# Layer-normalised multi-head attention followed by a routed expert feed-forward layer

A Trainium2 kernel in raw Bass, and a series of changes to it. Each change is traced through the code, then its result is given.

The attention part walks 16 batches in pairs: every engine runs the same step list, with a first pair, a `Fori` over the middle pairs and a last pair, and the counts in its waits are scaled by `at`. Query and key projections are split into three parts in `qk_part`, and the sync engine copies six part combinations per side into the stacked operands `qstk` and `kstk`, which alternate by batch. The tensor engine computes scores for row maxima, the negated maxima are copied into two extra `qstk` rows, and transposed scores are exponentiated and multiplied with the values. The expert part walks 32 groups, four per expert, through gather, pick, `h` and `down`, with `picked` and `mixed` alternating by group. Within each part, hand-placed semaphores order the engines, including at the two shared PSUM banks.

## The inputs

The reference program's inputs, by name, type and shape:

~~~text
L0_attn_hidden_states: float32 [16, 512, 256]
L0_attn_q_a: float32 [16, 256, 64]
L0_attn_q_b: float32 [16, 64, 16]
L0_attn_k_a: float32 [16, 256, 64]
L0_attn_k_b: float32 [16, 64, 16]
L0_attn_v_w: float32 [256, 256]
L0_attn_v_b: float32 [256]
L0_attn_o_w: float32 [256, 256]
L0_attn_o_b: float32 [256]
L0_ffn_choice_w: float32 [8, 256]
L0_ffn_w1: float32 [8, 256, 512]
L0_ffn_w2: float32 [8, 512, 256]
~~~

## The kernel

This version passes the check below. Parts that the changes do not touch are left out, as marked.

~~~python
import concourse.bass as bass
from concourse import mybir
from contextlib import ExitStack
B, T, D = 16, 512, 256
H, HD, R = 16, 16, 64
E, F = 8, 512
CAP = T * 2 // E
P = 128
TT, DT, FT = T // P, D // P, F // P
EPS = 1e-5
GH = 4
GB = H // GH
NG = B * GB
UN = 10
TERMS = ((0, 0), (0, 1), (1, 0), (0, 2), (2, 0), (1, 1))
KS = HD * len(TERMS)
SHIFT = 2
NEG = -1e30
GB4 = 4
EG = B // GB4
SCALE = 1.0 / HD ** 0.5
def unit_parts(t, transposed):
    pair, r = divmod(t, 5)
    a, b = 2 * pair, 2 * pair + 1
    parts = [[(a, 3)], [(a, 2), (a, 0)], [(a, 1), (b, 1)], [(b, 3)], [(b, 2), (b, 0)]][r]
    out, col = [], 0
    for h, i in parts:
        out.append((h, 3 - i if transposed else i, col, P * (i + 1)))
        col += P * (i + 1)
    return out
def slot_steps(b, g):
    G = GB * b + g
# ... lines 33 to 97 left out
def epilogue_steps():
    return [("yt", B - 1, 0), ("yt", B - 1, 1), *[("o", B - 1, tt) for tt in range(TT)]]
def pair_steps(i):
    return [s for b in (2 * i, 2 * i + 1) for g in range(GB) for s in slot_steps(b, g)]
def build(nc, x, q_a, q_b, k_a, k_b, v_w, v_b, o_w, o_b, choice_w, w1, w2, out):
    fp32, f32r, bf16 = mybir.dt.float32, mybir.dt.float32r, mybir.dt.bfloat16
    i32, u32 = mybir.dt.int32, mybir.dt.uint32
    ALU, ACT, AX = mybir.AluOpType, mybir.ActivationFunctionType, mybir.AxisListType
    PAIRS = B // 2
# ... lines 107 to 110 left out
    U_PAIR, S_PAIR = 48, 16
# ... lines 112 to 118 left out
    xn_dram = nc.dram_tensor("xn_rows", (B * T, D), fp32, kind="Internal").ap()
    xn_v = xn_dram.rearrange("(b t p) d -> b p t d", b=B, p=P)
    ctx = ExitStack()
    with ctx:
        def sem(name):
            return ctx.enter_context(nc.semaphore(name))
        def keep(name, shape, dt):
            return ctx.enter_context(nc.sbuf_tensor(name, shape, dt))
# ... lines 127 to 129 left out
        banks = [ctx.enter_context(nc.psum_tensor(f"bank{i}", [P, 512], fp32)) for i in range(8)]
        with ExitStack() as mem:
            def sb(name, shape, dt):
                return mem.enter_context(nc.sbuf_tensor(name, shape, dt))
# ... lines 134 to 207 left out
            SCORE, SCORET, Y, SHARED = banks[0:3], banks[3:5], banks[5], banks[6:8]
            FIRST, PER_PAIR = UN * 3, UN * GB * 2
            def score_bank(u):
                return (u if u < FIRST else (u - FIRST) % PER_PAIR) % 3
            def score_back(u):
                return next(d for d in range(1, 6) if score_bank(u - d) == score_bank(u))
            N_CONST = 10
            STACK_DMAS = 16 * 2 * len(TERMS)
            N_WEIGHTS = 16 * 13
            def program(eng, steps_fn):
                same = lambda value, per_pair: value
                steps_fn(prologue_steps() + pair_steps(0), same)
                with eng.Fori(1, PAIRS - 1) as i:
                    steps_fn(pair_steps(1), lambda value, per_pair: i * per_pair + (value - per_pair))
                steps_fn(pair_steps(PAIRS - 1) + epilogue_steps(), same)
            def bank_of(step):
                return unit_of[step] % 2
            def filled(step, at):
                return at(unit_of[step] // 2 + 1, U_PAIR // 2)
            def emptied(step, at):
                return at(unit_of[step] // 2 + 1, U_PAIR // 2)
            def split(step, at):
                return at(split_of[step] + 1, S_PAIR)
            block = mem.enter_context(nc.Block())
            @block.sync
            def _(sp):
                def steps(todo, at):
                    for step in todo:
# ... lines 236 to 239 left out
                                sp.sem_inc(sp_past, 1)
                            sp.dma_start(xln[:], x_v[at(n, 2)]).then_inc(x_in, 16)
                        elif kind == "lnapply":
                            sp.wait_ge(xn_done, at(n + 1, 2))
                            sp.sem_inc(sp_past, 1)
                            sp.dma_start(xn_v[at(n, 2)], xn[:]).then_inc(xn_stored, 16)
                        elif kind == "mid" and k % 2 == 1:
                            if n >= 2 and k == 1:
                                sp.wait_ge(scoret_ready, at(UN * GB * (n - 1), 8 * UN))
                                sp.sem_inc(sp_past, 1)
                            sp.wait_ge(lo_done, at(GB * n + k + 1, 2 * GB))
                            side = k // 2
                            stk = (qstk, kstk)[side][n % 2]
                            for t, term in enumerate(TERMS):
                                sp.dma_start(stk[HD * t:HD * t + HD, :, :],
                                             qk_part[term[side]][:, 2 * side:2 * side + 2, :]).then_inc(stacked[n % 2], 16)
                        elif kind == "maxt":
                            sp.wait_ge(shared_done[bank_of(step)], emptied(step, at))
                            sp.sem_inc(sp_past, 1)
                            b, g = divmod(n, GB)
                            for s in range(SHIFT):
                                sp.dma_start(qstk[b % 2][KS + s:KS + s + 1, GH * g:GH * g + GH, :],
                                             maxrow[n % 2][GH * s:GH * s + GH, :]).then_inc(max_in[n % 2], 16)
                        elif kind == "xres":
                            if n >= 1:
                                sp.wait_ge(out_stored, at(16 * n, 32))
                                sp.sem_inc(sp_past, 1)
                            sp.dma_start(xres[:], x_v[at(n, 2)]).then_inc(xres_in, 16)
                        elif kind == "o" and k == TT - 1:
                            sp.wait_ge(shared_done[bank_of(step)], emptied(step, at))
                            sp.sem_inc(sp_past, 1)
                            sp.wait_ge(shared_done[bank_of(("o", n, TT - 2))], emptied(("o", n, TT - 2), at))
                            sp.sem_inc(sp_past, 1)
                            sp.dma_start(out_v[at(n, 2)], xres[:]).then_inc(out_stored, 16)
# ... lines 274 to 277 left out
            def _(pool):
# ... lines 279 to 283 left out
                nc.gpsimd.memset(eps[:], EPS).then_inc(consts, 1)
                pool.wait_ge(zeroed, 4)
                nc.gpsimd.affine_select(out=ident[:], in_=ident[:], compare_op=ALU.not_equal, fill=1.0, base=0,
                                        pattern=[[-1, P]], channel_multiplier=1).then_inc(consts, 1)
# ... lines 288 to 293 left out
                for u in range(2):
                    nc.gpsimd.memset(vaug[u][:, :, :, HD:2 * HD], 1.0).then_inc(consts, 1)
                pool.wait_ge(consts, N_CONST - 2)
                nc.gpsimd.memset(kstk[0][KS:KS + SHIFT, :, :], 1.0).then_inc(consts, 1)
                nc.gpsimd.memset(kstk[1][KS:KS + SHIFT, :, :], 1.0).then_inc(consts, 1)
                def steps(todo, at):
                    for step in todo:
                        kind, n, k = step
                        if kind == "lnstat" and k == 1:
                            pool.wait_ge(mv_done, at(n + 1, 2))
                            if n >= 1:
                                pool.wait_ge(xn_done, at(n, 2))
                            nc.gpsimd.tensor_tensor(vareps[:], meanvar[:, :, 1], eps[:], ALU.add).then_inc(vareps_done, 1)
                            pool.wait_ge(vareps_done, at(n + 1, 2))
                            nc.gpsimd.tensor_tensor(rstd[:], vareps[:], mhalf[:], ALU.pow).then_inc(rstd_done, 1)
                        elif kind == "mid":
                            pool.wait_ge(mid_done, at(GB * n + k + 1, 2 * GB))
                            if n >= 1:
                                pool.wait_ge(stacked[(n - 1) % 2], at(STACK_DMAS * ((n - 1) // 2 + 1), STACK_DMAS))
                            nc.gpsimd.tensor_tensor(qk_part[2][:, k, :], rest[k % 2][:], qk_part[1][:, k, :],
                                                    ALU.subtract).then_inc(lo_done, 1)
                        elif kind == "xres":
                            pool.wait_ge(xres_in, at(16 * (n + 1), 32))
                            if n == 0:
                                pool.wait_ge(weights_in, N_WEIGHTS)
                            nc.gpsimd.tensor_tensor(xres[:], xres[:], ob_all[:].unsqueeze(1).to_broadcast([P, TT, D]),
                                                    ALU.add).then_inc(xres_done, 1)
                program(pool, steps)
            @block.scalar
            def _(act):
# ... lines 324 to 338 left out
                def steps(todo, at):
                    for step in todo:
# ... lines 341 to 343 left out
                        if kind == "foldt":
                            act.wait_ge(shared_ready[p], filled(step, at))
                            nc.scalar.activation(fold_t[k], src[:], ACT.Copy).then_inc(shared_done[p], 1)
                        elif kind == "fold":
                            act.wait_ge(shared_ready[p], filled(step, at))
                            w, dt = divmod(n, DT)
                            nc.scalar.activation(
                                wqk_hi[:, dt, D * w:D * w + D].rearrange("p (m j h) -> p m h j", m=2, h=8),
                                src[:, 0:D].rearrange("p (h m j) -> p m h j", m=2, h=8), ACT.Copy).then_inc(hi_done, 1)
                        elif kind == "wv":
                            act.wait_ge(shared_ready[p], filled(step, at))
                            nc.scalar.activation(wv_hi[:, n, :], src[:, 0:D + E], ACT.Copy).then_inc(hi_done, 1)
                        elif kind == "wo":
                            act.wait_ge(shared_ready[p], filled(step, at))
                            nc.scalar.activation(wo_hi[:, n, :], src[:, 0:D], ACT.Copy).then_inc(hi_done, 1)
                        elif kind == "xt":
                            act.wait_ge(shared_ready[p], filled(step, at))
                            nc.scalar.activation(xt_hi[:, k, :], src[:], ACT.Copy).then_inc(hi_done, 1)
                        elif kind == "yt":
                            act.wait_ge(shared_ready[p], filled(step, at))
                            nc.scalar.activation(yt_hi[:, k, :], src[:], ACT.Copy).then_inc(hi_done, 1)
                        elif kind == "qk":
                            act.wait_ge(shared_ready[p], filled(step, at))
                            if n >= 1 and k == 0:
                                act.wait_ge(stacked[(n - 1) % 2], at(STACK_DMAS * ((n - 1) // 2 + 1), STACK_DMAS))
                            nc.scalar.activation(qk_part[0][:, k, :], src[:], ACT.Copy).then_inc(hi_done, 1)
                        elif kind == "mid":
                            qk = ("qk", n, k)
                            act.wait_ge(shared_done[bank_of(qk)], emptied(qk, at))
                            nc.scalar.activation(qk_part[1][:, k, :], rest[k % 2][:], ACT.Copy).then_inc(mid_done, 1)
                        elif kind == "v":
                            act.wait_ge(shared_ready[p], filled(step, at))
                            nc.scalar.activation(logits[:, k, at(n, 2), :], src[:, D:D + E], ACT.Copy).then_inc(logit_done, 1)
                        elif kind == "maxt":
                            act.wait_ge(shared_ready[p], filled(step, at))
                            if n >= 2:
                                act.wait_ge(max_in[n % 2], at(32 * (n // 2), 128))
                            nc.scalar.activation(maxrow[n % 2][:], src[:].bitcast(bf16)[0:2 * GH, 0:T], ACT.Copy)\
                                .then_inc(shared_done[p], 1)
                        elif kind == "scoret":
                            act.wait_ge(scoret_ready, at(UN * n + k + 1, 8 * UN))
                            if k == 0 and n >= 2:
                                act.wait_ge(pv_ready, at(n - 1, 8))
                            nc.scalar.activation(probs[n % 2][:, 512 * k:512 * k + 512], SCORET[k % 2][:], ACT.Exp,
                                                 scale=SCALE).then_inc(exp_done, 1)
                        elif kind == "pv" and k == TT - 1:
                            act.wait_ge(pv_ready, at(n + 1, 8))
                            nc.scalar.activation(yraw[n % 2][:], Y[:], ACT.Copy).then_inc(yraw_done, 1)
                program(act, steps)
            @block.vector
            def _(dve):
                nc.vector.memset(foldb, 0.0).then_inc(foldb_zero, 1)
                def take_low(step, at, low, whole, high):
                    p = bank_of(step)
                    dve.wait_ge(hi_done, split(step, at))
                    nc.vector.tensor_tensor(low, whole, high, ALU.subtract).then_inc(shared_done[p], 1)
                def steps(todo, at):
                    for step in todo:
# ... lines 402 to 415 left out
                        elif kind == "lnapply":
                            dve.wait_ge(rstd_done, at(n + 1, 2))
                            if n >= 1:
                                dve.wait_ge(xn_stored, at(16 * n, 32))
                                prev = ("xt", n - 1, 1)
                                dve.wait_ge(shared_ready[bank_of(prev)], filled(prev, at))
                            for tt in range(TT):
                                last = nc.vector.tensor_scalar(xn[:, tt, :], xln[:, tt, :], meanvar[:, tt, 0:1],
                                                               rstd[:, tt:tt + 1], ALU.subtract, ALU.mult)
                            last.then_inc(xn_done, 1)
                        elif kind == "fold":
                            w, dt = divmod(n, DT)
                            view = "p (m j h) -> p m h j"
                            take_low(step, at, wqk_lo[:, dt, D * w:D * w + D].rearrange(view, m=2, h=8),
                                     src[:, 0:D].rearrange("p (h m j) -> p m h j", m=2, h=8),
                                     wqk_hi[:, dt, D * w:D * w + D].rearrange(view, m=2, h=8))
                        elif kind == "wv":
                            take_low(step, at, wv_lo[:, n, :], src[:, 0:D + E], wv_hi[:, n, :])
                        elif kind == "wo":
                            take_low(step, at, wo_lo[:, n, :], src[:, 0:D], wo_hi[:, n, :])
                        elif kind == "xt":
# ... lines 437 to 443 left out
                        elif kind == "v":
                            dve.wait_ge(logit_done, at(4 * n + k + 1, 8))
                            nc.vector.tensor_tensor(vaug[n % 2][:, k, :, 0:HD],
                                                    src[:, 0:D].rearrange("p (h j) -> p h j", h=H),
                                                    vb_all[:].rearrange("p (h j) -> p h j", h=H), ALU.add)\
                                .then_inc(shared_done[p], 1)
                        elif kind == "score":
                            u = UN * n + k
# ... lines 452 to 463 left out
                            if k == UN - 1:
                                if n >= 2:
                                    prev = ("maxt", n - 2, 0)
                                    dve.wait_ge(shared_ready[bank_of(prev)], filled(prev, at))
                                dve.wait_ge(score_done, at(u + 1, 8 * UN))
                                nc.vector.tensor_scalar(negmax[n % 2][:, :, 0, :], rowmax[n % 2][:], -1.0, None, ALU.mult)\
                                    .then_inc(neghi_done, 1)
                                dve.wait_ge(neghi_done, at(n + 1, 8))
                                nc.vector.scalar_tensor_tensor(out=negmax[n % 2][:, :, 1, :], in0=rowmax[n % 2][:],
                                                               scalar=-1.0, in1=negmax[n % 2][:, :, 0, :],
                                                               op0=ALU.mult, op1=ALU.subtract).then_inc(negmax_done, 1)
                        elif kind == "ytr":
                            dve.wait_ge(shared_ready[p], filled(step, at))
                            y4 = src[:].rearrange("p (q h c) -> p q h c", q=TT, h=GH)
                            if n >= 1:
                                prev = ("ytr", n - 1, 0)
                                dve.wait_ge(shared_done[bank_of(prev)], emptied(prev, at))
                            nc.vector.reciprocal(rden[:], y4[:, :, :, HD]).then_inc(rden_done, 1)
                            dve.wait_ge(rden_done, at(n + 1, 8))
                            if n % GB == 0 and n >= GB:
                                prev = ("yt", n // GB - 1, 1)
                                dve.wait_ge(shared_ready[bank_of(prev)], filled(prev, at))
                            g = n % GB
                            nc.vector.tensor_tensor(
# ... lines 488 to 497 left out
            def _(pe):
                pe.wait_ge(consts, N_CONST)
                pe.wait_ge(weights_in, N_WEIGHTS)
                def three_passes(dst, left_hi, left_lo, right_hi, right_lo):
                    todo = [(left(dt), right(dt)) for dt in range(DT)
                            for left, right in ((left_hi, right_hi), (left_hi, right_lo), (left_lo, right_hi))]
                    for m, (a, b) in enumerate(todo):
                        last = nc.tensor.matmul(dst, a, b, start=m == 0, stop=m == len(todo) - 1)
                    return last
                def qk_passes(dst, mt, dt):
                    cols = slice(P * mt, P * mt + P)
                    for m, (a, b) in enumerate(((wqk_hi, xt_hi), (wqk_hi, xt_lo), (wqk_lo, xt_hi))):
                        last = nc.tensor.matmul(dst, a[:, dt, cols], b[:, dt, :],
                                                start=dt == 0 and m == 0, stop=dt == DT - 1 and m == 2)
                    return last
                def await_units(step, sources, at):
                    other = [s for s in sources if bank_of(s) != bank_of(step)] if step in unit_of else sources
                    for u in range(2):
                        mine = [s for s in other if bank_of(s) == u]
                        if mine:
                            pe.wait_ge(shared_done[u], emptied(max(mine, key=unit_of.get), at))
                def steps(todo, at):
                    for step in todo:
# ... lines 521 to 523 left out
                        if step in unit_of:
                            p, dst = bank_of(step), SHARED[bank_of(step)]
                            if unit_of[step] >= 2 and kind != "qk":
                                pe.wait_ge(shared_done[p], at(unit_of[step] // 2, U_PAIR // 2))
                        if kind == "foldt":
                            w, dt = divmod(n, DT)
# ... lines 530 to 534 left out
                        elif kind == "fold":
                            await_units(step, [("foldt", n, half) for half in range(2)], at)
                            for c in range(H // 2):
                                last = nc.tensor.matmul(dst[:, 2 * HD * c:2 * HD * c + 2 * HD],
# ... lines 539 to 550 left out
                        elif kind == "xt":
                            pe.wait_ge(xn_done, at(n + 1, 2))
                            for tt in range(TT):
                                last = nc.tensor.transpose(dst[:, P * tt:P * tt + P], xn[:, tt, P * k:P * k + P], ident[:])
# ... lines 555 to 565 left out
                                         lambda dt: wv_hi[:, dt, :], lambda dt: wv_lo[:, dt, :]).then_inc(shared_ready[p], 1)
                        elif kind == "score":
                            u, (b, g) = UN * n + k, divmod(n, GB)
                            if u >= 3:
                                pe.wait_ge(score_done, at(u - score_back(u) + 1, 8 * UN))
                            if g == 0 and k == 0:
                                pe.wait_ge(stacked[b % 2], at(STACK_DMAS * (b // 2 + 1), STACK_DMAS))
                            for h, i, col, width in unit_parts(k, False):
                                last = nc.tensor.matmul(SCORE[score_bank(UN * n + k)][:, col:col + width],
                                                        qstk[b % 2][0:KS, GH * g + h, P * i:P * i + P],
                                                        kstk[b % 2][0:KS, GH * g + h, 0:width], start=True, stop=True)
                            last.then_inc(score_ready, 1)
                        elif kind == "maxt":
                            pe.wait_ge(negmax_done, at(n + 1, 8))
                            for i in range(TT):
                                last = nc.tensor.transpose(dst[:].bitcast(bf16)[0:2 * GH, P * i:P * i + P],
                                                           negmax[n % 2][:, i, :, :].rearrange("p s h -> p (s h)"), ident_bf[:])
                            last.then_inc(shared_ready[p], 1)
                        elif kind == "scoret":
                            u, (b, g) = UN * n + k, divmod(n, GB)
                            if u >= 2:
                                pe.wait_ge(exp_done, at(u - 1, 8 * UN))
                            if k == 0:
                                pe.wait_ge(max_in[n % 2], at(32 * (n // 2 + 1), 128))
                            for h, j, col, width in unit_parts(k, True):
                                nc.tensor.matmul(SCORET[k % 2][:, col:col + width],
# ... lines 592 to 596 left out
                        elif kind == "pv":
                            b, g = divmod(n, GB)
                            if k == 0:
                                pe.wait_ge(exp_done, at(UN * (n + 1), 8 * UN))
                                if g == 0:
                                    await_units(step, [("v", b, tt) for tt in range(TT)], at)
                                if n >= 1:
                                    pe.wait_ge(yraw_done, at(n, 8))
                            where = {(h, j): (512 * t + col, width) for t in range(UN)
                                     for h, j, col, width in unit_parts(t, True)}
# ... lines 607 to 614 left out
                        elif kind == "ytr":
                            pe.wait_ge(yraw_done, at(n + 1, 8))
                            for i in range(TT):
                                last = nc.tensor.transpose(dst[:, P * i:P * i + P], yraw[n % 2][:, P * i:P * i + P], ident[:])
                            last.then_inc(shared_ready[p], 1)
                        elif kind == "yt":
                            await_units(step, [("ytr", GB * n + g, 0) for g in range(GB)], at)
                            for tt in range(TT):
                                last = nc.tensor.transpose(dst[:, P * tt:P * tt + P], ytok[:, tt, P * k:P * k + P], ident[:])
# ... lines 624 to 632 left out
def expert_steps(e):
    out = []
    for grp in range(EG):
        n = EG * e + grp
        out += [("h", n, ft) for ft in range(FT)]
        if grp == EG - 1 and e + 1 < E:
            out.append(("w1", e + 1, 0))
        if n + 1 < E * EG:
            out += [("pick", n + 1, dt) for dt in range(DT)]
        if n + 3 < E * EG:
            out.append(("gather", n + 3, 0))
        out += [("down", n, j) for j in range(GB4 // 2)]
        if grp == EG - 1 and e + 1 < E:
            out.append(("w2", e + 1, 0))
    return out
def experts(nc, sem, ident, logits, banks, xn_dram, out_rows, w1, w2):
    fp32, f32r = mybir.dt.float32, mybir.dt.float32r
    i32, u32 = mybir.dt.int32, mybir.dt.uint32
    ALU, ACT, AX = mybir.AluOpType, mybir.ActivationFunctionType, mybir.AxisListType
    BE = B * E
    assert BE == P and CAP == P
    w1_v = w1.rearrange("e (t p) f -> e p t f", p=P)
    w2_v = w2.rearrange("e (t p) d -> e p t d", p=P)
    start_steps = [("w1", 0, 0), ("w2", 0, 0), ("gather", 0, 0), ("gather", 1, 0),
                   ("pick", 0, 0), ("pick", 0, 1), ("gather", 2, 0)]
    with ExitStack() as mem:
        def sb(name, shape, dt):
            return mem.enter_context(nc.sbuf_tensor(name, shape, dt))
        gate = sb("gate", [P, TT, BE], fp32)
        gsum = sb("gsum", [P, TT * B], fp32)
        ranked = [sb(f"ranked{u}", [P, T], fp32) for u in range(2)]
# ... lines 664 to 673 left out
        w2_raw = sb("w2_raw", [P, FT, D], fp32)
        w1_hi, w1_lo = sb("w1_hi", [P, DT, F], f32r), sb("w1_lo", [P, DT, F], f32r)
        w2_hi, w2_lo = sb("w2_hi", [P, FT, D], f32r), sb("w2_lo", [P, FT, D], f32r)
        picked = [sb(f"picked{u}", [P, GB4, D], fp32) for u in range(2)]
        pt_hi, pt_lo = sb("pt_hi", [P, DT, T], f32r), sb("pt_lo", [P, DT, T], f32r)
        hid = [sb(f"hid{u}", [P, T], fp32) for u in range(2)]
        hid_hi, hid_lo = sb("hid_hi", [P, FT, T], f32r), sb("hid_lo", [P, FT, T], f32r)
        mixed = [sb(f"mixed{u}", [P, GB4, D], fp32) for u in range(2)]
        PICK, UP, DOWN = banks[0:2], banks[2:6], banks[6:8]
        pool_past, sp_past = sem("pool_past2"), sem("sp_past2")
        gate_step = sem("gate_step")
        gate_exp = sem("gate_exp")
        ids = sem("ids")
# ... lines 687 to 697 left out
        def program(eng, steps_fn):
            same = lambda value, per_expert: value
            steps_fn(start_steps + expert_steps(0), same)
            with eng.Fori(1, E - 1) as e:
                steps_fn(expert_steps(1), lambda value, per_expert: e * per_expert + (value - per_expert))
            steps_fn(expert_steps(E - 1), same)
# ... lines 704 to 706 left out
            def steps(todo, at):
                for kind, n, k in todo:
                    if kind == "w1":
                        if n >= 1:
                            sp.wait_ge(w1_done, at(n, 1))
                            sp.sem_inc(sp_past, 1)
                        sp.dma_start(w1_raw[:], w1_v[at(n, 1)]).then_inc(w1_in, 16)
                    elif kind == "w2":
                        if n >= 1:
                            sp.wait_ge(w2_done, at(n, 1))
                            sp.sem_inc(sp_past, 1)
                        sp.dma_start(w2_raw[:], w2_v[at(n, 1)]).then_inc(w2_in, 16)
            def ahead(todo, at):
                steps([(kind, n, k) for kind, n, k in todo if kind in ("w1", "w2")], at)
            program(sp, ahead)
        @block.gpsimd
        def _(pool):
            nc.gpsimd.iota(first_i[0][:], pattern=[[0, 1]], base=0, channel_multiplier=1).then_inc(ids, 1)
            def steps(todo, at):
                for kind, n, k in todo:
                    grp = n % EG
                    if kind == "gather":
                        pool.wait_ge(sel_done, at(n + 1, EG))
                        if n >= 2:
                            pool.wait_ge(pick_ready, at(DT * (n - 1), EG * DT))
                        pool.sem_inc(pool_past, 1)
                        for j in range(GB4):
                            nc.gpsimd.indirect_dma_start(
                                out=picked[n % 2][:, j, :], out_offset=None, in_=xn_dram,
                                in_offset=bass.IndirectOffsetOnAxis(ap=row_sel[grp][:, j, :], axis=0)).then_inc(gathered[grp], 16)
                    elif kind == "down" and k == GB4 // 2 - 1:
                        pool.wait_ge(mixed_done, at((GB4 // 2) * (n + 1), EG * GB4 // 2))
# ... lines 739 to 776 left out
        def _(dve):
            count = [0]
            def then(ins):
                count[0] += 1
                ins.then_inc(gate_step, 1)
                dve.wait_ge(gate_step, count[0])
# ... lines 783 to 808 left out
            def steps(todo, at):
                for kind, n, k in todo:
                    grp = n % EG
                    if kind == "w1":
                        dve.wait_ge(w1_high, at(n + 1, 1))
                        nc.vector.tensor_tensor(w1_lo[:], w1_raw[:], w1_hi[:], ALU.subtract).then_inc(w1_done, 1)
                    elif kind == "w2":
                        dve.wait_ge(w2_high, at(n + 1, 1))
                        nc.vector.tensor_tensor(w2_lo[:], w2_raw[:], w2_hi[:], ALU.subtract).then_inc(w2_done, 1)
                    elif kind == "gather":
                        if n >= EG:
                            dve.wait_ge(added[grp], at(16 * GB4 * (n // EG), 16 * GB4))
                        of = slice(GB4 * grp, GB4 * grp + GB4)
                        e = at(n // EG, 1)
                        nc.vector.tensor_copy(gate_sel[grp][:], gates[:, of, bass.ds(e, 1)])
                        nc.vector.tensor_copy(row_sel[grp][:], rows[:, of, bass.ds(e, 1)]).then_inc(sel_done, 1)
                    elif kind == "pick":
                        dve.wait_ge(pick_hi, at(DT * n + k + 1, DT * EG))
                        nc.vector.tensor_tensor(pt_lo[:, k, :], PICK[k][:], pt_hi[:, k, :], ALU.subtract).then_inc(pick_done, 1)
                    elif kind == "h":
                        u = FT * n + k
                        dve.wait_ge(silu_done, at(u + 1, FT * EG))
                        nc.vector.tensor_copy(hid_hi[:, k, :], hid[k % 2][:]).then_inc(hid_high, 1)
                        dve.wait_ge(hid_high, at(u + 1, FT * EG))
                        nc.vector.tensor_tensor(hid_lo[:, k, :], hid[k % 2][:], hid_hi[:, k, :], ALU.subtract).then_inc(hid_done, 1)
                    elif kind == "down":
                        u = GB4 // 2 * n + k
                        dve.wait_ge(down_ready, at(u + 1, GB4 // 2 * EG))
                        dve.wait_ge(sel_done, at(n + 1, EG))
                        if n >= 2 and k == 0:
                            dve.wait_ge(added[(n - 2) % EG], at(16 * GB4 * ((n - 2) // EG + 1), 16 * GB4))
                        for t in range(2):
                            j = 2 * k + t
# ... lines 842 to 846 left out
        def _(pe):
            pe.wait_ge(gate_step, 5)
            for tt in range(TT):
                last = nc.tensor.transpose(PICK[0][:, P * tt:P * tt + P], gate[:, tt, :], ident[:])
            last.then_inc(rank_ready, 1)
            pe.wait_ge(gate_step, 8 + 3 * (CAP // 8) - 1 + 2)
            nc.tensor.transpose(PICK[1][:, 0:P], top_row[:], ident[:])
            nc.tensor.transpose(PICK[1][:, P:2 * P], top[:], ident[:]).then_inc(rank_ready, 1)
            pe.wait_ge(gate_step, 8 + 3 * (CAP // 8) - 1 + 4)
            def steps(todo, at):
                for kind, n, k in todo:
                    if kind == "pick":
                        if k == 0:
                            pe.wait_ge(gathered[n % EG], at(16 * GB4 * (n // EG + 1), 16 * GB4))
                        if n >= 1:
                            pe.wait_ge(pick_done, at(DT * (n - 1) + k + 1, DT * EG))
                        for j in range(GB4):
                            last = nc.tensor.transpose(PICK[k][:, P * j:P * j + P], picked[n % 2][:, j, P * k:P * k + P], ident[:])
                        last.then_inc(pick_ready, 1)
                    elif kind == "h":
                        u = FT * n + k
                        if k == 0:
                            pe.wait_ge(pick_done, at(DT * (n + 1), DT * EG))
                            if n % EG == 0:
                                pe.wait_ge(w1_done, at(n // EG + 1, 1))
                        if n >= 1:
                            pe.wait_ge(silu_done, at(u - FT + 1, FT * EG))
                        f = slice(P * k, P * k + P)
                        todo_mm = [(a[:, dt, f], b[:, dt, :]) for dt in range(DT)
# ... lines 876 to 879 left out
                    elif kind == "down":
                        u = GB4 // 2 * n + k
                        if k == 0:
                            pe.wait_ge(hid_done, at(FT * (n + 1), FT * EG))
                            if n % EG == 0:
                                pe.wait_ge(w2_done, at(n // EG + 1, 1))
                        if n >= 1:
                            pe.wait_ge(mixed_done, at(u - 1, GB4 // 2 * EG))
                        for t in range(2):
                            r = slice(P * (2 * k + t), P * (2 * k + t) + P)
                            todo_mm = [(a[:, ft, r], b[:, ft, :]) for ft in range(FT)
                                       for a, b in ((hid_hi, w2_hi), (hid_hi, w2_lo), (hid_lo, w2_hi))]
                            for m, (a, b) in enumerate(todo_mm):
                                last = nc.tensor.matmul(DOWN[k][:, D * t:D * t + D], a, b, start=m == 0, stop=m == len(todo_mm) - 1)
                        last.then_inc(down_ready, 1)
            program(pe, steps)
_INS = ["L0_attn_hidden_states", "L0_attn_q_a", "L0_attn_q_b", "L0_attn_k_a", "L0_attn_k_b", "L0_attn_v_w",
        "L0_attn_v_b", "L0_attn_o_w", "L0_attn_o_b", "L0_ffn_choice_w", "L0_ffn_w1", "L0_ffn_w2"]
def kernel(**inputs):
# ... lines 899 to 903 left out
    for name in _INS:
        a = np.ascontiguousarray(inputs[name])
        arrays[f"in_{name}"] = a
        args.append(nc.dram_tensor(f"in_{name}", a.shape, mybir.dt.from_np(a.dtype), kind="ExternalInput").ap())
    out = nc.dram_tensor("out_rows", (B, T, D), mybir.dt.float32, kind="ExternalOutput").ap()
# ... lines 909 to 912 left out
~~~

## The check

Each version is built for the chip and then run in the instruction-level simulator with its race detector on. The run must end, and the outputs must be finite and agree with the reference within bounds. A version can fail by a data race (a PSUM bank conflict among them), a semaphore race, a deadlock, NaN or inf, wrong values, a read of memory that it has not written, or a refusal by the build. The simulator fills memory that was never written with NaN and refuses most reads of bytes that still belong to an earlier tile.

## Change 1, to the kernel above

~~~diff
--- before.py
+++ after.py
@@ -212,7 +212,6 @@
             def score_back(u):
                 return next(d for d in range(1, 6) if score_bank(u - d) == score_bank(u))
             N_CONST = 10
-            STACK_DMAS = 16 * 2 * len(TERMS)
             N_WEIGHTS = 16 * 13
             def program(eng, steps_fn):
                 same = lambda value, per_pair: value
@@ -243,23 +242,16 @@
                             sp.wait_ge(xn_done, at(n + 1, 2))
                             sp.sem_inc(sp_past, 1)
                             sp.dma_start(xn_v[at(n, 2)], xn[:]).then_inc(xn_stored, 16)
-                        elif kind == "mid" and k % 2 == 1:
-                            if n >= 2 and k == 1:
+                        elif kind == "mid":
+                            if n >= 2 and k == 0:
                                 sp.wait_ge(scoret_ready, at(UN * GB * (n - 1), 8 * UN))
                                 sp.sem_inc(sp_past, 1)
                             sp.wait_ge(lo_done, at(GB * n + k + 1, 2 * GB))
-                            side = k // 2
+                            side, half = divmod(k, 2)
                             stk = (qstk, kstk)[side][n % 2]
                             for t, term in enumerate(TERMS):
-                                sp.dma_start(stk[HD * t:HD * t + HD, :, :],
-                                             qk_part[term[side]][:, 2 * side:2 * side + 2, :]).then_inc(stacked[n % 2], 16)
-                        elif kind == "maxt":
-                            sp.wait_ge(shared_done[bank_of(step)], emptied(step, at))
-                            sp.sem_inc(sp_past, 1)
-                            b, g = divmod(n, GB)
-                            for s in range(SHIFT):
-                                sp.dma_start(qstk[b % 2][KS + s:KS + s + 1, GH * g:GH * g + GH, :],
-                                             maxrow[n % 2][GH * s:GH * s + GH, :]).then_inc(max_in[n % 2], 16)
+                                sp.dma_start(stk[HD * t:HD * t + HD, 8 * half:8 * half + 8, :],
+                                             qk_part[term[side]][:, k, :]).then_inc(stacked[n % 2], 16)
                         elif kind == "xres":
                             if n >= 1:
                                 sp.wait_ge(out_stored, at(16 * n, 32))
@@ -309,7 +301,7 @@
                         elif kind == "mid":
                             pool.wait_ge(mid_done, at(GB * n + k + 1, 2 * GB))
                             if n >= 1:
-                                pool.wait_ge(stacked[(n - 1) % 2], at(STACK_DMAS * ((n - 1) // 2 + 1), STACK_DMAS))
+                                pool.wait_ge(stacked[(n - 1) % 2], at(384 * ((n - 1) // 2 + 1), 384))
                             nc.gpsimd.tensor_tensor(qk_part[2][:, k, :], rest[k % 2][:], qk_part[1][:, k, :],
                                                     ALU.subtract).then_inc(lo_done, 1)
                         elif kind == "xres":
@@ -349,7 +341,7 @@
                             w, dt = divmod(n, DT)
                             nc.scalar.activation(
                                 wqk_hi[:, dt, D * w:D * w + D].rearrange("p (m j h) -> p m h j", m=2, h=8),
-                                src[:, 0:D].rearrange("p (h m j) -> p m h j", m=2, h=8), ACT.Copy).then_inc(hi_done, 1)
+                                src[:, 0:D].rearrange("p (m h j) -> p m h j", m=2, h=8), ACT.Copy).then_inc(hi_done, 1)
                         elif kind == "wv":
                             act.wait_ge(shared_ready[p], filled(step, at))
                             nc.scalar.activation(wv_hi[:, n, :], src[:, 0:D + E], ACT.Copy).then_inc(hi_done, 1)
@@ -365,7 +357,7 @@
                         elif kind == "qk":
                             act.wait_ge(shared_ready[p], filled(step, at))
                             if n >= 1 and k == 0:
-                                act.wait_ge(stacked[(n - 1) % 2], at(STACK_DMAS * ((n - 1) // 2 + 1), STACK_DMAS))
+                                act.wait_ge(stacked[(n - 1) % 2], at(384 * ((n - 1) // 2 + 1), 384))
                             nc.scalar.activation(qk_part[0][:, k, :], src[:], ACT.Copy).then_inc(hi_done, 1)
                         elif kind == "mid":
                             qk = ("qk", n, k)
@@ -380,6 +372,11 @@
                                 act.wait_ge(max_in[n % 2], at(32 * (n // 2), 128))
                             nc.scalar.activation(maxrow[n % 2][:], src[:].bitcast(bf16)[0:2 * GH, 0:T], ACT.Copy)\
                                 .then_inc(shared_done[p], 1)
+                            act.wait_ge(shared_done[p], emptied(step, at))
+                            b, g = divmod(n, GB)
+                            for s in range(SHIFT):
+                                act.dma_start(qstk[b % 2][KS + s:KS + s + 1, GH * g:GH * g + GH, :],
+                                              maxrow[n % 2][GH * s:GH * s + GH, :]).then_inc(max_in[n % 2], 16)
                         elif kind == "scoret":
                             act.wait_ge(scoret_ready, at(UN * n + k + 1, 8 * UN))
                             if k == 0 and n >= 2:
@@ -427,7 +424,7 @@
                             w, dt = divmod(n, DT)
                             view = "p (m j h) -> p m h j"
                             take_low(step, at, wqk_lo[:, dt, D * w:D * w + D].rearrange(view, m=2, h=8),
-                                     src[:, 0:D].rearrange("p (h m j) -> p m h j", m=2, h=8),
+                                     src[:, 0:D].rearrange("p (m h j) -> p m h j", m=2, h=8),
                                      wqk_hi[:, dt, D * w:D * w + D].rearrange(view, m=2, h=8))
                         elif kind == "wv":
                             take_low(step, at, wv_lo[:, n, :], src[:, 0:D + E], wv_hi[:, n, :])
@@ -569,7 +566,7 @@
                             if u >= 3:
                                 pe.wait_ge(score_done, at(u - score_back(u) + 1, 8 * UN))
                             if g == 0 and k == 0:
-                                pe.wait_ge(stacked[b % 2], at(STACK_DMAS * (b // 2 + 1), STACK_DMAS))
+                                pe.wait_ge(stacked[b % 2], at(384 * (b // 2 + 1), 384))
                             for h, i, col, width in unit_parts(k, False):
                                 last = nc.tensor.matmul(SCORE[score_bank(UN * n + k)][:, col:col + width],
                                                         qstk[b % 2][0:KS, GH * g + h, P * i:P * i + P],
~~~

Stacking copies go out per `mid` step with a count of 384, the fold's head order becomes `(m h j)`, and the scalar queue issues the `maxrow` copies. Two things are to be checked: whether the fold order puts each head in the `stk` row that `8 * half` addresses, and whether the `maxrow` copies start only after `maxrow` is written and earlier readers of `qstk` are done.

In the order `(m h j)` the column of `src` is 128m + 16h + j, head 8m + h. Both engines read it so, and both write weight column 128m + 8j + h. The projection therefore puts that head on partition 8j + h of `qk_part[..][:, k, :]`, where `half` is m. The copy spreads 128 partitions over 16 rows and 8 slots, so head 8m + h lands in slot `8 * half` + h. Four `mid` steps of six copies add 4 × 6 × 16 = 384, the new count in every wait.

The activation that writes `maxrow[n % 2]` increments `shared_done[p]`, and `act.wait_ge(shared_done[p], emptied(step, at))` includes that increment. Outside `qk`, whose wait is left out, the tensor engine refills the bank only after earlier units are drained, so the copies follow the write. Overwriting `maxrow` waits for 32 × (n // 2) on `max_in`.

The copies touch rows `KS` and `KS + 1`; score matmuls read `0:KS`. `maxt` of batch b follows its scores, these follow its stacking copies, and these follow `scoret_ready` at 40(b − 1), which covers every `scoret` through batch b − 2.

Verdict: it passes the check.

Result: the version passed the check.

## Change 2, on top of change 1

~~~diff
--- before.py
+++ after.py
@@ -341,7 +341,7 @@
                             w, dt = divmod(n, DT)
                             nc.scalar.activation(
                                 wqk_hi[:, dt, D * w:D * w + D].rearrange("p (m j h) -> p m h j", m=2, h=8),
-                                src[:, 0:D].rearrange("p (m h j) -> p m h j", m=2, h=8), ACT.Copy).then_inc(hi_done, 1)
+                                src[:, 0:D].rearrange("p (h m j) -> p m h j", m=2, h=8), ACT.Copy).then_inc(hi_done, 1)
                         elif kind == "wv":
                             act.wait_ge(shared_ready[p], filled(step, at))
                             nc.scalar.activation(wv_hi[:, n, :], src[:, 0:D + E], ACT.Copy).then_inc(hi_done, 1)
~~~

The scalar engine's fold into `wqk_hi` reads `src` in the order `(h m j)`, while the vector engine's fold into `wqk_lo` stays as it was. Two things are to be checked: whether `wqk_hi` and `wqk_lo` take each element from the same column of `src`, and whether the head order in `wqk_hi` matches the `8 * half` rows of `stk`.

The scalar engine now stores in weight column 128m + 8j + h the value rounded from `src` column 32h + 16m + j, head 2h + m. `take_low` waits on `hi_done`, then fills the same weight column of `wqk_lo` with `src` column 128m + 16h + j, head 8m + h, minus that stored value. The columns differ, so `wqk_lo` is a full-size difference and no longer a remainder. Still, `wqk_hi` plus `wqk_lo` is head 8m + h in every column, up to the rounding of `wqk_lo`.

By itself `wqk_hi` has the order 2h + m, which does not match slot `8 * half` + h. But `qk_passes` accumulates `wqk_hi`·`xt_hi`, `wqk_hi`·`xt_lo` and `wqk_lo`·`xt_hi` in one group. The first and third passes together are the sum of the two weights times `xt_hi`, which is head 8m + h.

The misordered `wqk_hi` is left alone only against `xt_lo`, the small part that rounding to `xt_hi` drops. Partition 8j + h of half m thus carries head 8m + h into its own slot, with an error of rounding size. No wait or count changes.

Verdict: it passes the check.

Result: the version passed the check.

## Change 3, to the kernel above

~~~diff
--- before.py
+++ after.py
@@ -639,12 +639,13 @@
             out.append(("w1", e + 1, 0))
         if n + 1 < E * EG:
             out += [("pick", n + 1, dt) for dt in range(DT)]
-        if n + 3 < E * EG:
-            out.append(("gather", n + 3, 0))
-        out += [("down", n, j) for j in range(GB4 // 2)]
-        if grp == EG - 1 and e + 1 < E:
-            out.append(("w2", e + 1, 0))
-    return out
+        if n + 2 < E * EG:
+            out.append(("gather", n + 2, 0))
+        if n >= 1:
+            out += [("down", n - 1, j) for j in range(GB4 // 2)]
+        if grp == 0 and e >= 1:
+            out.append(("w2", e, 0))
+    return out + [("down", n, j) for j in range(GB4 // 2) if e == E - 1]
 def experts(nc, sem, ident, logits, banks, xn_dram, out_rows, w1, w2):
     fp32, f32r = mybir.dt.float32, mybir.dt.float32r
     i32, u32 = mybir.dt.int32, mybir.dt.uint32
@@ -654,7 +655,7 @@
     w1_v = w1.rearrange("e (t p) f -> e p t f", p=P)
     w2_v = w2.rearrange("e (t p) d -> e p t d", p=P)
     start_steps = [("w1", 0, 0), ("w2", 0, 0), ("gather", 0, 0), ("gather", 1, 0),
-                   ("pick", 0, 0), ("pick", 0, 1), ("gather", 2, 0)]
+                   ("pick", 0, 0), ("pick", 0, 1)]
     with ExitStack() as mem:
         def sb(name, shape, dt):
             return mem.enter_context(nc.sbuf_tensor(name, shape, dt))
@@ -677,7 +678,8 @@
         picked = [sb(f"picked{u}", [P, GB4, D], fp32) for u in range(2)]
         pt_hi, pt_lo = sb("pt_hi", [P, DT, T], f32r), sb("pt_lo", [P, DT, T], f32r)
         hid = [sb(f"hid{u}", [P, T], fp32) for u in range(2)]
-        hid_hi, hid_lo = sb("hid_hi", [P, FT, T], f32r), sb("hid_lo", [P, FT, T], f32r)
+        hid_hi = [sb(f"hid_hi{u}", [P, FT, T], f32r) for u in range(2)]
+        hid_lo = [sb(f"hid_lo{u}", [P, FT, T], f32r) for u in range(2)]
         mixed = [sb(f"mixed{u}", [P, GB4, D], fp32) for u in range(2)]
         PICK, UP, DOWN = banks[0:2], banks[2:6], banks[6:8]
         pool_past, sp_past = sem("pool_past2"), sem("sp_past2")
@@ -828,9 +830,9 @@
                     elif kind == "h":
                         u = FT * n + k
                         dve.wait_ge(silu_done, at(u + 1, FT * EG))
-                        nc.vector.tensor_copy(hid_hi[:, k, :], hid[k % 2][:]).then_inc(hid_high, 1)
+                        nc.vector.tensor_copy(hid_hi[n % 2][:, k, :], hid[k % 2][:]).then_inc(hid_high, 1)
                         dve.wait_ge(hid_high, at(u + 1, FT * EG))
-                        nc.vector.tensor_tensor(hid_lo[:, k, :], hid[k % 2][:], hid_hi[:, k, :], ALU.subtract).then_inc(hid_done, 1)
+                        nc.vector.tensor_tensor(hid_lo[n % 2][:, k, :], hid[k % 2][:], hid_hi[n % 2][:, k, :], ALU.subtract).then_inc(hid_done, 1)
                     elif kind == "down":
                         u = GB4 // 2 * n + k
                         dve.wait_ge(down_ready, at(u + 1, GB4 // 2 * EG))
@@ -888,7 +890,7 @@
                         for t in range(2):
                             r = slice(P * (2 * k + t), P * (2 * k + t) + P)
                             todo_mm = [(a[:, ft, r], b[:, ft, :]) for ft in range(FT)
-                                       for a, b in ((hid_hi, w2_hi), (hid_hi, w2_lo), (hid_lo, w2_hi))]
+                                       for a, b in ((hid_hi[n % 2], w2_hi), (hid_hi[n % 2], w2_lo), (hid_lo[n % 2], w2_hi))]
                             for m, (a, b) in enumerate(todo_mm):
                                 last = nc.tensor.matmul(DOWN[k][:, D * t:D * t + D], a, b, start=m == 0, stop=m == len(todo_mm) - 1)
                         last.then_inc(down_ready, 1)
~~~

Each group's `down` moves one group later, `hid_hi` and `hid_lo` get two buffers, gathers run two groups ahead, and the `w2` load moves. Two things are to be checked: whether `down` of group `n - 2` has finished reading `hid_hi[n % 2]` and `hid_lo[n % 2]` before `h` of group `n` writes them, and whether `w2_hi` and `w2_lo` change only after the previous expert's last `down`.

Iteration n of every list now holds `h` n, `pick` n + 1, `gather` n + 2 and `down` n − 1. The earlier reader of `hid_hi[n % 2]` and `hid_lo[n % 2]` is `down` n − 2, in iteration n − 1. There the vector engine passes `dve.wait_ge(down_ready, at(u + 1, GB4 // 2 * EG))` with u = 2(n − 2) + 1, a count of 2n − 2. The last matmul of each unit raises `down_ready`, so both units have read their buffer before the vector engine writes `h` n, and `down` n − 1 uses the other one.

`("w2", e, 0)` directly follows the `down` steps of group 4e − 1. Before writing `w2_lo` the vector engine has waited there for `down_ready` at 8e, every unit of the earlier experts. The diff leaves the writer of `w2_hi` alone; its step keeps its number and the same two `down` steps before it. `down` 4e then waits for `w2_done` at e + 1.

Gathers 0 and 1 start, iterations 0 to 29 add 2 to 31, and `gather` n + 2 waits on `added` for group n − 2, whose `down` stands one iteration earlier.

Verdict: it passes the check.

Result: the version passed the check.

## Change 4, on top of change 3

~~~diff
--- before.py
+++ after.py
@@ -655,7 +655,7 @@
     w1_v = w1.rearrange("e (t p) f -> e p t f", p=P)
     w2_v = w2.rearrange("e (t p) d -> e p t d", p=P)
     start_steps = [("w1", 0, 0), ("w2", 0, 0), ("gather", 0, 0), ("gather", 1, 0),
-                   ("pick", 0, 0), ("pick", 0, 1)]
+                   ("pick", 0, 0), ("pick", 0, 1), ("gather", 2, 0)]
     with ExitStack() as mem:
         def sb(name, shape, dt):
             return mem.enter_context(nc.sbuf_tensor(name, shape, dt))
~~~

The step `("gather", 2, 0)` is added to the end of `start_steps`, with `expert_steps` unchanged. Two things are to be checked: whether each group is gathered exactly once over `start_steps` and `expert_steps`, so that `sel_done` and `gathered[grp]` match their waits, and whether no gather writes `picked[n % 2]` while the transposes of a `pick` step read it.

`start_steps` now gathers groups 0, 1 and 2. `expert_steps(0)` begins with n = 0, where `out.append(("gather", n + 2, 0))` lists group 2 again. The printed GpSimd branches handle no step between the two. Each asks for `sel_done` at 3 and `pick_ready` at `DT * (n - 1)` = 2, and once the first gather has passed, both counts are already met for the second.

So four `indirect_dma_start` calls write `picked[0][:, j, :]`, and four more write the same bytes with no wait on `gathered[2]` between them. The Trainium skill's page "DMA: Bandwidth & Descriptors" states that sharing a queue or engine does not order two DMAs; only the full completion count does. The two sets of writes are a data race.

At the second place `pick_ready` protects the transposes of `pick` 0, but `pick` 2 waits for 64 on `gathered[2]` while 128 increments are in flight. `pick` 6 waits for 128, which group 2 alone supplies, so it could read `picked[0]` before its own rows land. These faults come later, since the repeated gather is GpSimd's very next step.

Verdict: it fails with a data race.

Result: the version failed with a data race.

~~~text
RaceCondition: Single-core race (core 0)
WRITE(picked0) without proper synchronization with prior op WRITE(picked0) that updates gathered2 to 16, but this WRITE only waited on gathered2 >= 0. Both are SDMA packets (numbered per (queue, engine) ring, over the whole run, in the order their producers registered them): prior is packets on SWDGE queue 0 (qPoolDynamic) engines 0,1,2,3,4,5,6,7,8,9,10,11,12,13,14,15 (#8 on engine 0); current is packets on SWDGE queue 0 (qPoolDynamic) engines 0,1,2,3,4,5,6,7,8,9,10,11,12,13,14,15 (#12 on engine 0): same ring (engine 0), but no packet from #8 up to (not including) #12 carries DMB or WB, and a  [cut]
[cut]
~~~

## Change 5, to the kernel above

~~~diff
--- before.py
+++ after.py
@@ -349,7 +349,7 @@
                             w, dt = divmod(n, DT)
                             nc.scalar.activation(
                                 wqk_hi[:, dt, D * w:D * w + D].rearrange("p (m j h) -> p m h j", m=2, h=8),
-                                src[:, 0:D].rearrange("p (h m j) -> p m h j", m=2, h=8), ACT.Copy).then_inc(hi_done, 1)
+                                src[:, 0:D].rearrange("p (m h j) -> p m h j", m=2, h=8), ACT.Copy).then_inc(hi_done, 1)
                         elif kind == "wv":
                             act.wait_ge(shared_ready[p], filled(step, at))
                             nc.scalar.activation(wv_hi[:, n, :], src[:, 0:D + E], ACT.Copy).then_inc(hi_done, 1)
~~~

The scalar engine's fold into `wqk_hi` reads `src` in the order `(m h j)` instead of `(h m j)`. Two things are to be checked: whether the vector engine's `take_low` subtracts from each column of `src` the `wqk_hi` value rounded from that same column, and whether the head order in `wqk_hi` matches the one in which the stacking copies fill `qstk` and `kstk`.

The scalar engine now writes weight column 128m + 8j + h of `wqk_hi` from `src` column 128m + 16h + j, head 8m + h. `take_low` waits on `hi_done` and then subtracts that stored value from `src` column 32h + 16m + j, head 2h + m, still read as `(h m j)`. The two columns are not the same. `wqk_lo` therefore holds a full-size difference, and `wqk_hi` plus `wqk_lo` gives head 2h + m at each weight column, up to the rounding of `wqk_lo`.

The stacking copy reads `[:, 2 * side:2 * side + 2, :]` and fills 16 slots per row, so partition 8j + h with block m goes to slot 2h + m. The order in `wqk_hi` alone does not match this; the order of the sum does. `qk_passes` adds `wqk_hi`·`xt_hi` and `wqk_lo`·`xt_hi` into one group, which is head 2h + m times `xt_hi`.

The remaining pass, `wqk_hi`·`xt_lo`, is the only one where the wrong head counts, and `xt_lo` is just what rounding to `xt_hi` leaves over. Every slot receives its own head with an error of rounding size, and all waits keep their counts.

Verdict: it passes the check.

Result: the version passed the check.
